# A change to a kernel

A Trainium2 kernel in raw Bass. Each change is traced through the code before it is run; then its result is given, and at the end why.

## The inputs

From the reference program:

~~~python
kernel_name = 'mk_gnn_resnorm_d4_gnn_r16_69f51c'
~~~

The reference program's inputs, by name, type and shape:

~~~text
x: float32 [6250, 128]
src: int32 [206250]
dst: int32 [206250]
edge_attr_16: float32 [206250, 16]
L0_gnn_W: float32 [128, 128]
L0_gnn_edge_w: float32 [16, 128]
L0_gnn_b: float32 [128]
L1_gnn_W_l: float32 [128, 128]
L1_gnn_b_l: float32 [128]
L1_gnn_W_r: float32 [128, 128]
L2_gnn_weight: float32 [128, 128]
L2_gnn_bias: float32 [128]
L3_gnn_gcn_w: float32 [128, 128]
L3_gnn_gcn_b: float32 [128]
L3_gnn_lin_w: float32 [128, 128]
L3_gnn_lin_b: float32 [128]
L3_gnn_gate_w: float32 [128, 128]
L3_gnn_gate_b: float32 [128]
L3_gnn_bn_gamma: float32 [128]
L3_gnn_bn_beta: float32 [128]
~~~

## The kernel

This version passes the check below. Parts that the changes do not touch are left out, as marked.

~~~python
from contextlib import ExitStack
import concourse.bass as bass
from concourse import mybir
F32 = mybir.dt.float32
F16 = mybir.dt.float16
I32 = mybir.dt.int32
ALU = mybir.AluOpType
ACT = mybir.ActivationFunctionType
AX = mybir.AxisListType
N = 6250
E = 206250
D = 128
ED = 16
P = 128
NB = -(-N // P)
NP = NB * P
T8 = 8
SN = 32
# ... lines 19 to 41 left out
BT = 7
NT = NB // BT
CH = 16
CN = CH * SN
NPAIR = NP // (2 * CN)
TAIL = NP - 2 * NPAIR * CN
SCALE = 1024.0
LAST = N - (NB - 1) * P
NCH = 2 * NPAIR + 1
XT_CUT = NT // 2 + 1
CB = CN // P
# ... lines 53 to 55 left out
NCK = NA // CHJ
# ... lines 57 to 62 left out
REDO_ROWS = 3 + 3 * NT
NJOB = NH - 2
(W_L0, W_L1, W_R1, W_L2, W_GCN, W_LIN, W_GATE) = range(7)
(B_L0, B_L1, B_L2, B_GCN, B_LIN, B_GATE, BN_GAMMA, BN_BETA) = range(8)
def in_loop_jobs():
    folds, turns, lins, sums = {}, {}, {}, {}
    done = [0] * NCK
    ready, to_turn, to_lin = [], [], []
# ... lines 71 to 92 left out
FOLDS, TURNS_X, LINS, SUMS, DONE = in_loop_jobs()
LAST_JOBS = [(NCK - 1, b, min(JB, LB - b)) for b in range(DONE[NCK - 1], LB, JB)] + [(NCK - 1, LB, NL)]
# ... lines 95 to 103 left out
def build(nc, xT_d, x_d, ea_d, src_d, dst_d, next_d, edges_d, firstq_d, first16_d, half_d, w_d, vec_d, out_d):
    ctx = ExitStack()
    with ctx:
        def sb(name, shape, dt=F32):
            return ctx.enter_context(nc.sbuf_tensor(name, shape, dt))
# ... lines 109 to 119 left out
        ones = sb("ones", [P, P])
        ident16 = sb("ident16", [P, P], F16)
        wts = sb("wts", [P, 7, D])
        vecs = sb("vecs", [P, 8, D])
# ... lines 124 to 164 left out
        first16_f = scratch[:, 2 * QN:2 * QN + NPB * FN].rearrange("p (b j) -> p b j", j=FN)
        at = [BIG[:, 0:CH * NB * SN], BIG[:, CH * NB * SN:]]
        yT = sb("yT", [P, YW])
        parts = yT[:, 0:NP].bitcast(F16).rearrange("p (b s f) -> p s b f", s=2, f=D)
        tmp = sb("tmp", [P, 5, BT * D])
        stage = tmp[:, 0:4, :].rearrange("p a b -> p (a b)")[:, 0:NB * SN].bitcast(F16).rearrange("p (h n) -> p h n", h=2)
        flat = tmp[:, :, :].rearrange("p a b -> p (a b)")
        xn = [tmp[:, k, :].rearrange("p (b f) -> p b f", f=D) for k in (0, 1)]
        xs = [tmp[:, k, :].rearrange("p (b f) -> p b f", f=D) for k in (2, 3)]
        xnT = tmp[:, 4, :].rearrange("p (b f) -> p b f", f=D)
        aggT, zpre, zT, gate = ([flat[:, (2 * k + c) * CN:(2 * k + c + 1) * CN] for c in range(2)] for k in range(4))
        bn_row = flat[:, 0:4 * D].rearrange("p (k f) -> p k f", f=D)
        less = flat[:, NB * SN:NB * SN + T]
        ring.append(flat[:, NB * SN:NB * SN + CHJ * JB * SN // 2].bitcast(F16))
        assert NB * SN + CHJ * JB * SN // 2 <= 4 * BT * D
        xn_l = flat[:, 0:NL * D].rearrange("p (b f) -> p b f", f=D)
        xnT_l = flat[:, NL * D:2 * NL * D]
        prep = flat[:, 4 * BT * D:4 * BT * D + 7 * P].rearrange("p (k e) -> p k e", e=P)
        hi_i = prep[:, 0, :].bitcast(I32)
        lo_key = prep[:, 1:3, :]
        key_raw, key_up = prep[:, 3, :], prep[:, 3, :]
        unused = prep[:, 4:7, :]
        g_deg = sb("g_deg", [P, 2, NB])
        fast_deg = sb("fast_deg", [P, 2, NB])
        small = sb("small", [P, 14, NB])
        deg, sdeg, scale_l1, src_l2, dst_l2, src_l3, dst_l3, self_l3 = (small[:, k, :] for k in range(8))
        roots = small[:, 8:11, :]
        on_l1, on_l2, on_l3 = (small[:, k, :] for k in range(11, 14))
        stats = sb("stats", [P, 2, BT, 6])
        mv_turn = sb("mv_turn", [P, 2, BT, 2])
        mean_var = sb("mean_var", [P, NB, 2])
        rstd = sb("rstd", [P, NB])
        shift = sb("shift", [P, NB])
# ... lines 198 to 203 stand in the diff
        before_16 = sb("before_16", [P, NPB])
        first_q = sb("first_q", [P, NPB], I32)
        first_edge = sb("first_edge", [P, NPB], I32)
        below = sb("below", [P, NPB, 3])
        pair_deg = sb("pair_deg", [P, NPB, 2])
        cols_key = sb("cols_key", [P, KW])
        cols_pf = sb("cols_pf", [P, P])
        cols = sb("cols", [P, P + KW], F16)
# ... lines 212 to 215 left out
        rows_d = nc.dram_tensor("rows", [NP, 2 * D], F16, kind="Internal").ap()
# ... lines 217 to 223 left out
        g_sum = at[1].bitcast(F32)[:, 0:NP]
        g_block = msg[:, 0, :]
        PB = ctx.enter_context(nc.psum_tensor("pb", [P, 8, 512], F32))
        s_in = {n: sem("in_" + n) for n in ("w", "edge_w", "xT0", "xT1", "vecs", "src", "edges", "firsts", "rows", "x")}
# ... lines 228 to 264 left out
        s_norm = sems("norm_", "sqrt recip ready")
        s_walk = {2: sems("walk2_", "xn0 xn1 xs0 xs1 hi0 hi1 lo yb0 yb1"),
                  3: sems("walk3_", "xn0 xn1 xs0 xs1 hi0 hi1 lo tp0 tp1 xnT lin y st0 st1"),
                  4: sems("walk4_", "xn0 xn1 st0 st1")}
        S = sems("dense_", "at0 at1 main0 main1 evac0 evac1 lin0 lin1 y0 y1 stats0 stats1")
        s_deg = sems("deg_", "pairs col root")
        s_gated = sems("gated_", "z0 z1 zt0 zt1 zts0 zts1 gate0 gate1 g0 g1 mix0 mix1")
        s_off = sem("fast_path_off_known")
        s_g = [sems("general0_", "in gathered0 place ew msg hot mm sum used done")] + 3 * [
            sems("general_", "table in gathered1 gathered2 gathered3 place msg hot mm sum used block lin done")]
        s_bn = sem("bn_dve")
        s_bn_pe = sem("bn_pe")
        s_bn_act = sem("bn_act")
        s_bn_pool = sem("bn_pool")
        s_x3 = sem("x3_back")
        block = ctx.enter_context(nc.Block())
        LAST_BANK = [0] + [(1, 4, 5)[i % 3] for i in range(NCK - 1)]
        def needs(q):
            return (min(CB * q + CB, NB) * P - 1) // CD + 1 if (min(CB * q + CB, NB) * P - 1) // CD < NCK - 1 else NCK - 1
# ... lines 284 to 291 left out
        def walk(eng, fn):
            with eng.Fori(0, NT // 2) as p:
                for s in range(2):
                    fn(2 * p + s, s, p)
            if NT % 2:
                fn(NT - 1, 0, NT // 2)
        def walk_ahead(eng, ahead, fn):
            assert NT % 2
            ahead(0, 0, 0)
            with eng.Fori(0, NT // 2) as p:
# ... lines 302 to 305 left out
            fn(NT - 1, 0, NT // 2)
        def of(k, c, p):
            return (k - 2) * (NPAIR + 1 - c) + p
        def job_bank(n):
            return PB[:, 2 + (n + 1) % 2, WIN:WIN + CD]
        def group(a, g):
            return a[:, GB * g:GB * g + GB, :]
        def piece_of(r, size):
            return ring[r][:, 0:CHJ * size * SN].rearrange("p (h n) -> p h n", h=CHJ)
        def blocks(a, t):
            return a[:, bass.ds(t * BT, BT), :]
        def chunks(eng, fn):
            with eng.Fori(0, NPAIR) as p:
# ... lines 319 to 325 stand in the diff
        def off(eng):
            eng.wait_ge(s_off, 12)
            return eng.value_load(off_i[0:1, 0:1], min_val=0, max_val=1)
        def general_sync(sp, k, g_off):
            g = s_g[k]
            before = max(k - 1, 0)
            with sp.If(g_off > 0):
                if k == 0:
                    sp.wait_ge(s_pe, NH + 1)
                    sp.wait_ge(s_msg, 2 * NH)
                else:
                    if k == 1:
                        sp.wait_ge(s_redo["dve"], REDO_ROWS + 5 * NT)
                    else:
                        sp.wait_ge(s_walk[k]["lo"], NT)
                    for part_of in range(2):
                        sp.dma_start(rows_d[:, part_of * D:part_of * D + D].rearrange("(b p) f -> p b f", p=P), parts_v[part_of]).then_inc(g["table"], 16)
                with sp.Fori(0, NH) as n:
                    sp.wait_ge(g["used"], before * NH + n)
                    sp.dma_start(g_src[:, :], src_d[:, bass.ds(n * T8, T8)]).then_inc(g["in"], 16)
                    sp.dma_start(g_dst[:, :], dst_d[:, bass.ds(n * T8, T8)]).then_inc(g["in"], 16)
                    if k == 0:
                        sp.dma_start(ea[:, 0, :], ea_d[bass.ds(n, 1), :, :].rearrange("o p n -> (o p) n")).then_inc(g["in"], 16)
                sp.wait_ge(g["done"], before + 1)
        def general_pool(pool, k, g_off):
            g = s_g[k]
            before = max(k - 1, 0)
            with pool.If(g_off > 0):
                if k > 0:
                    pool.wait_ge(g["table"], 32 * (before + 1))
                with pool.Fori(0, NH) as n:
                    pool.wait_ge(g["in"], before * NH * loads(k) + n * loads(k) + loads(k))
                    pool.sem_inc(s_seen, 1)
                    for t in range(T8):
                        nc.gpsimd.indirect_dma_start(g_rows[k][:, t, :], None, rows_d if k > 0 else xw_d,
                                                     bass.IndirectOffsetOnAxis(ap=g_src[:, t:t + 1], axis=0)).then_inc(g[f"gathered{k}"], 16)
        def loads(k):
            return 48 if k == 0 else 32
        def general_pe(pe, k, g_off):
            g = s_g[k]
            before = max(k - 1, 0)
            with pe.If(g_off > 0):
# ... lines 368 to 392 left out
                if k > 0:
                    with pe.Fori(0, NB) as b:
                        pe.wait_ge(g["block"], before * NB + b + 1)
                        pe.wait_ge(g["lin"], before * NB + b)
                        nc.tensor.matmul(PB[:, 4, 0:D], g_block, wts[:, WGT[k], :], start=True, stop=True).then_inc(g["mm"], 1)
                pe.wait_ge(g["done"], before + 1)
        def general_dve(v, k, g_off):
            g = s_g[k]
            before = max(k - 1, 0)
            with v.If(g_off > 0):
# ... lines 403 to 405 left out
                else:
                    if k == 1:
                        v.wait_ge(s_redo["dve"], REDO_ROWS + 5 * NT)
                    if k == 2:
                        for s in range(2):
                            v.wait_ge(s_walk[k][f"yb{s}"], TURNS[s])
                    if k == 3:
                        v.wait_ge(s_walk[k]["y"], 2 * NT)
                    nc.vector.memset(g_sum, 0.0)
                with v.Fori(0, NH) as n:
# ... lines 416 to 419 left out
                    nc.vector.tensor_scalar(g_pad[:, :], g_place[:, 0, :], float(N), float(4 * NP), ALU.is_ge, ALU.mult).then_inc(g["place"], 1)
                    v.wait_ge(g["place"], before * NH * (NB + 3) + n * (NB + 3) + 2)
                    nc.vector.tensor_tensor(g_place[:, 1, :], g_place[:, 1, :], g_pad[:, :], ALU.add).then_inc(g["place"], 1)
                    if k == 0:
                        v.wait_ge(g["ew"], n + 1)
                        v.wait_ge(g[f"gathered{k}"], n * (16 * T8) + 16 * T8)
                        for q in range(2):
                            nc.vector.tensor_tensor(msg[:, 4 * q:4 * q + 4, :], PB[:, q, :].rearrange("p (t f) -> p t f", f=D), g_rows[0][:, 4 * q:4 * q + 4, :], ALU.mult).then_inc(g["msg"], 1)
                    with v.Fori(0, NB) as b:
# ... lines 429 to 432 left out
                        else:
                            nc.vector.tensor_tensor(g_hot_src, cols_pf[:, :].unsqueeze(1).broadcast_to([P, T8, P]), g_place[:, 1, :].unsqueeze(2).broadcast_to([P, T8, P]), ALU.is_equal).then_inc(g["hot"], 1)
                        v.wait_ge(g["mm"], before * (NH + 1) * NB + n * NB + b + 1)
                        nc.vector.tensor_scalar(g_place[:, :, :], g_place[:, :, :], float(-P), None, ALU.add).then_inc(g["place"], 1)
                        v.wait_ge(g["sum"], before * NH * NB + n * NB + b)
                        if k == 0:
                            nc.vector.tensor_tensor(x[:, bass.ds(b, 1), :], x[:, bass.ds(b, 1), :], PB[:, 2:3, 0:D], ALU.add)
                            nc.vector.tensor_tensor(g_deg[:, :, bass.ds(b, 1)], g_deg[:, :, bass.ds(b, 1)], PB[:, 3, 0:2].unsqueeze(2), ALU.add).then_inc(g["sum"], 1)
                        else:
                            nc.vector.tensor_tensor(g_sum[:, bass.ds(b * P, P)], g_sum[:, bass.ds(b * P, P)], PB[:, 2, 0:P], ALU.add).then_inc(g["sum"], 1)
# ... lines 443 to 446 left out
                if k > 0:
                    with v.Fori(0, NB) as b:
                        v.wait_ge(g["mm"], before * (NH + 1) * NB + NH * NB + b)
                        nc.vector.tensor_copy(g_block, g_sum[:, bass.ds(b * P, P)]).then_inc(g["block"], 1)
                        v.wait_ge(g["mm"], before * (NH + 1) * NB + NH * NB + b + 1)
                        nc.vector.scalar_tensor_tensor(out=Y_OF[k][:, bass.ds(b, 1), :].rearrange("p o f -> p (o f)"), in0=PB[:, 4, 0:D], scalar=DST_SCALE[k][:, bass.ds(b, 1)],
                                                       in1=Y_OF[k][:, bass.ds(b, 1), :].rearrange("p o f -> p (o f)"), op0=ALU.mult, op1=ALU.add).then_inc(g["lin"], 1)
                    v.wait_ge(g["lin"], (before + 1) * NB)
                v.sem_inc(g["done"], 1)
        @block.sync
        def _(sp):
# ... lines 458 to 464 left out
            sp.dma_start(half_i, half_d.broadcast_to([P, NH])).then_inc(s_in["edges"], 16)
# ... lines 466 to 476 left out
            sp.dma_start(next_i, next_d).then_inc(s_in["rows"], 16)
# ... lines 478 to 490 left out
            with nc.allow_non_contiguous_dma(reason="6400 counts, once"):
                sp.dma_start(deg_d.rearrange("(b p a) -> p b a", p=P, a=2), pair_deg[:, :, :]).then_inc(s_degst, 16)
                sp.wait_ge(s_degst, 16)
                sp.dma_start(fast_deg[:, 1, :], deg_d[0:NP].rearrange("(b p) -> p b", p=P)).then_inc(s_degin, 16)
# ... lines 495 to 504 left out
            with sp.If(g_off > 0):
                sp.wait_ge(s_redo["dve"], 1)
                sp.dma_start(x[:, 0:NB - 1, :], x_d[0:(NB - 1) * P, :].rearrange("(b p) f -> p b f", p=P)).then_inc(s_redo["x"], 16)
                sp.dma_start(x[0:LAST, NB - 1, :], x_d[(NB - 1) * P:N, :]).then_inc(s_redo["x"], 16)
            general_sync(sp, 0, g_off)
            general_sync(sp, 1, g_off)
            for k in (2, 3):
                general_sync(sp, k, g_off)
                def load(p, cs, nb):
                    for c in cs:
                        sp.wait_ge(S[f"main{c}"], of(k, c, p))
                        nh = nb * P // SN
                        sp.dma_start(at_d_of(c, nh), at_d[bass.ds(2 * CH * p + CH * c, nh), :, :].rearrange("h p n -> p h n")).then_inc(S[f"at{c}"], 16)
# ... lines 518 to 520 left out
            for c in range(2):
                sp.wait_ge(S[f"main{c}"], of(4, c, 0))
                sp.wait_ge(s_walk[3][f"st{c}"], 16 * TURNS[c])
            sp.dma_start(x3b, x3_d.rearrange("(b p) f -> p b f", p=P)).then_inc(s_x3, 16)
            Wk = s_walk[4]
            def store(t, s, p):
                sp.wait_ge(Wk[f"xn{s}"], p + 1)
                if p is NT // 2 and s == 0:
                    sp.dma_start(out_d[t * BT * P:(NB - 1) * P, :].rearrange("(b p) f -> p b f", p=P), xn[s][:, 0:BT - 1, :]).then_inc(Wk[f"st{s}"], 16)
                    sp.dma_start(out_d[(NB - 1) * P:N, :], xn[s][0:LAST, BT - 1, :]).then_inc(Wk[f"st{s}"], 16)
                else:
                    sp.dma_start(out_d[bass.ds(t * (BT * P), BT * P), :].rearrange("(b p) f -> p b f", p=P), xn[s]).then_inc(Wk[f"st{s}"], 16)
            walk(sp, store)
            sp.wait_ge(Wk["st0"], 16 * (NT // 2 + 2 * (NT % 2)))
            sp.wait_ge(Wk["st1"], 16 * TURNS[1])
        @block.gpsimd
        def _(pool):
# ... lines 538 to 551 left out
            nc.gpsimd.memset(eps_ln[:, 3:4], 0.0)
            nc.gpsimd.iota(valid[:, :], [[0, 1]], base=0, channel_multiplier=1, allow_small_or_imprecise_dtypes=True).then_inc(s_const, 1)
            for b in range(NPB):
# ... lines 555 to 557 left out
                nc.gpsimd.indirect_dma_start(first16_i[:, b, :], None, first16_d,
                                             bass.IndirectOffsetOnAxis(ap=first_q[:, b:b + 1], axis=0)).then_inc(s_f16, 16)
            def slots_in(b):
# ... lines 561 to 563 left out
                nc.gpsimd.indirect_dma_start(slots[:, b % 2, :, :].rearrange("p e k -> p (e k)"), None, edges_d,
                                             bass.IndirectOffsetOnAxis(ap=first_edge[:, b:b + 1], axis=0)).then_inc(s_slot[b % 2], 16)
            pool.wait_ge(s_tab, 5)
            pool.wait_ge(s_rowxw, 2 * NT)
# ... lines 568 to 573 left out
            for n in range(NH):
# ... lines 575 to 577 left out
                for t in range(n * T8, min(n * T8 + T8, ET)):
                    nc.gpsimd.indirect_dma_start(gath[:, T8 * (n % NG) + t % T8, :], None, xw_d,
                                                 bass.IndirectOffsetOnAxis(ap=src_i[:, t:t + 1], axis=0)).then_inc(s_gath[n % NG], 16)
# ... lines 581 to 584 left out
            general_pool(pool, 1, g_off)
            for k, bias in ((2, B_L2), (3, None)):
                Wk = s_walk[k]
                def residual(t, s, p):
                    pool.wait_ge(Wk[f"xn{s}"], p + 1)
                    if k < 3:
                        nc.gpsimd.tensor_tensor(blocks(y, t), xn[s], vecs[:, bias, :].unsqueeze(1).broadcast_to([P, BT, D]), ALU.add).then_inc(Wk[f"yb{s}"], 1)
                    else:
# ... lines 593 to 600 stand in the diff
            nc.vector.tensor_copy(firstq_f, firstq_i).then_inc(s_tab, 1)
            v.wait_ge(s_const, 1)
            v.wait_ge(s_tab, 1)
            for b in range(NPB):
                if b >= 4:
                    v.wait_ge(s_cut, b - 3)
                last = nc.vector.tensor_scalar(less[:, b % 4 * QN:b % 4 * QN + QN - 1], firstq_f[:, 1:QN], pair_dst[:, b:b + 1], None, ALU.is_lt, ALU.add, accum_out=before_q[:, b:b + 1]).then_inc(s_cut, 1)
                if b % 5 == 4:
                    v.wait_ge(s_cut, b + 1)
                    nc.vector.tensor_scalar(first_q[:, b - 4:b + 1], before_q[:, b - 4:b + 1], float(FN), None, ALU.mult).then_inc(s_q, 1)
            v.wait_ge(s_in["w"], 32)
            nc.vector.tensor_copy(yT[:, :], bias_l0[:, 0:1].broadcast_to([P, YW]))
            v.wait_ge(s_in["edges"], 48)
            nc.vector.tensor_tensor(rel[:, :].rearrange("p (n t) -> p n t", t=T8), dst_i.rearrange("p (n t) -> p n t", t=T8),
                                    half_i.unsqueeze(2).broadcast_to([P, NH, T8]), ALU.subtract).then_inc(s_tab, 1)
            v.wait_ge(s_f16, 16 * NPB)
            nc.vector.tensor_tensor(first16_f[:, :, 1:FN], first16_i[:, :, 1:FN], pair_dst[:, :].unsqueeze(2).broadcast_to([P, NPB, FN - 1]), ALU.is_lt).then_inc(s_tab, 1)
            v.wait_ge(s_tab, 3)
            nc.vector.tensor_reduce(out=before_16[:, :], in_=first16_f[:, :, 1:FN], axis=AX.X, op=ALU.add).then_inc(s_tab, 1)
            v.wait_ge(s_tab, 4)
            nc.vector.scalar_tensor_tensor(out=before_16[:, :], in0=before_q[:, :], scalar=float(FN), in1=before_16[:, :], op0=ALU.mult, op1=ALU.add).then_inc(s_cut, 1)
            v.wait_ge(s_cut, NPB + 1)
            nc.vector.tensor_scalar(first_edge[:, :], before_16[:, :], float(2 * FE), None, ALU.mult).then_inc(s_tab, 1)
# ... lines 624 to 628 left out
            def window_hot(n):
                at_tile = T8 * (n % 2)
                nc.vector.tensor_tensor(hot_win[:, at_tile:at_tile + T8, :], cols_pf[:, 0:WIN].unsqueeze(1).broadcast_to([P, T8, WIN]),
                                        rel[:, n * T8:n * T8 + T8].unsqueeze(2).broadcast_to([P, T8, WIN]), ALU.is_equal).then_inc(s_hotw, 1)
            cuts = [NPB + 1]
            def cut_step(instruction):
                instruction.then_inc(s_cut, 1)
                cuts[0] += 1
            def split_slots(b):
# ... lines 638 to 648 left out
                nc.vector.tensor_scalar(lo_key[:, 1, :], key_up, float(KW), None, ALU.min).then_inc(s_prep, 1)
# ... lines 650 to 653 left out
            def hots(j):
# ... lines 655 to 661 left out
                nc.vector.tensor_tensor(hot_key[:, at_pair:at_pair + NPR, :], cols[:, P:P + KW].unsqueeze(1).broadcast_to([P, NPR, KW]),
                                        lokeyT[:, b % 3, P + c:P + c + NPR].unsqueeze(2).broadcast_to([P, NPR, KW]), ALU.is_equal).then_inc(s_hot, 1)
# ... lines 664 to 672 left out
            def job_out(m):
                bank = job_bank(m)
                if m in FOLDS:
                    g = FOLDS[m]
                    if g == 0:
                        v.wait_ge(s_in["x"], 32)
                        v.wait_ge(s_in["vecs"], 16)
# ... lines 680 to 682 left out
                elif m in LINS:
                    g = LINS[m]
                    nc.vector.tensor_tensor(group(x, g), bank[:, 0:GB * P].rearrange("p (b f) -> p b f", f=D), vecs[:, B_L1, :].unsqueeze(1).broadcast_to([P, GB, D]), ALU.add).then_inc(s_jev, 1)
# ... lines 686 to 693 left out
            def fold_shift(n):
                if n - 5 in FOLDS:
# ... lines 696 to 698 left out
                    nc.vector.scalar_tensor_tensor(out=shift[:, at_g], in0=mean_var[:, at_g, 0], scalar=-1.0, in1=rstd[:, at_g], op0=ALU.mult, op1=ALU.mult).then_inc(s_frs, 1)
            def fold_stats(n):
# ... lines 701 to 714 left out
                if n - 4 in FOLDS:
                    g = FOLDS[n - 4]
                    v.wait_ge(s_fsq, g + 1)
                    nc.vector.reciprocal(rstd[:, GB * g:GB * g + GB], rstd[:, GB * g:GB * g + GB]).then_inc(s_frs, 1)
                if n - 6 in FOLDS:
                    g = FOLDS[n - 6]
                    v.wait_ge(s_fhi, g + 1)
                    nc.vector.scalar_tensor_tensor(out=group(parts_v[1], g), in0=xn_g, scalar=SCALE, in1=group(parts_v[0], g), op0=ALU.mult, op1=ALU.subtract).then_inc(s_part, 1)
            window_hot(0)
            for n in range(NH):
                v.wait_ge(s_pe, n + 1)
                v.wait_ge(s_gath[n % NG], 16 * T8 * (n // NG) + 16 * min(T8, ET - n * T8))
                for q in range(2):
                    nc.vector.tensor_tensor(msg[:, T8 * (n % 2) + 4 * q:T8 * (n % 2) + 4 * q + 4, :], PB[:, q, :].rearrange("p (t f) -> p t f", f=D),
                                            gath[:, T8 * (n % NG) + 4 * q:T8 * (n % NG) + 4 * q + 4, :], ALU.mult).then_inc(s_msg, 1)
# ... lines 730 to 822 left out
            def y_out(q):
                nb = min(CB, NB - CB * q)
                v.wait_ge(s_ylin, q + 1)
                for b in range(nb):
                    row = x[:, CB * q + b, :]
                    last = nc.vector.scalar_tensor_tensor(out=row, in0=PB[:, 2 + q % 2, b * P:b * P + P], scalar=scale_l1[:, CB * q + b:CB * q + b + 1], in1=row, op0=ALU.mult, op1=ALU.add)
                last.then_inc(s_y, 1)
            def y_stats(q):
                nb = min(CB, NB - CB * q)
# ... lines 832 to 854 left out
            def redo_stats(done):
                for t in range(NT):
# ... lines 857 to 859 left out
                    v.wait_ge(s_redo["dve"], done + 2 * t + 1)
# ... lines 861 to 863 left out
                    v.wait_ge(s_redo["dve"], done + 2 * t + 2)
            def norm(k):
                v.wait_ge(s_norm["sqrt"], k - 1)
                nc.vector.reciprocal(rstd[:, :], rstd[:, :]).then_inc(s_norm["recip"], 1)
                v.wait_ge(s_norm["recip"], k - 1)
                nc.vector.scalar_tensor_tensor(out=shift[:, :], in0=mean_var[:, :, 0], scalar=-1.0, in1=rstd[:, :], op0=ALU.mult, op1=ALU.mult).then_inc(s_norm["ready"], 1)
            g_off = off(v)
            v.wait_ge(s_yst, 2 * NCH)
            with v.If(g_off > 0):
                nc.vector.memset(x[:, NB - 1, :], 0.0).then_inc(s_redo["dve"], 1)
                v.wait_ge(s_redo["x"], 32)
                for t in range(NT):
                    nc.vector.tensor_tensor(blocks(x, t), blocks(x, t), vecs[:, B_L0, :].unsqueeze(1).broadcast_to([P, BT, D]), ALU.add).then_inc(s_redo["dve"], 1)
                v.wait_ge(s_redo["dve"], 1 + NT)
            general_dve(v, 0, g_off)
            with v.If(g_off > 0):
                redo_stats(1 + NT)
                v.wait_ge(s_redo["act"], 1)
                nc.vector.reciprocal(rstd[:, :], rstd[:, :]).then_inc(s_redo["dve"], 1)
                v.wait_ge(s_redo["dve"], REDO_ROWS - 1)
                nc.vector.scalar_tensor_tensor(out=shift[:, :], in0=mean_var[:, :, 0], scalar=-1.0, in1=rstd[:, :], op0=ALU.mult, op1=ALU.mult).then_inc(s_redo["dve"], 1)
                for t in range(NT):
                    at_t = REDO_ROWS + 5 * t
                    v.wait_ge(s_redo["act"], 2 + 2 * t)
                    nc.vector.tensor_scalar(xs[0], xn[0], SCALE, None, ALU.mult).then_inc(s_redo["dve"], 1)
# ... lines 889 to 893 left out
                    nc.vector.tensor_tensor(blocks(parts_v[1], t), xs[0], blocks(parts_v[0], t), ALU.subtract).then_inc(s_redo["dve"], 1)
# ... lines 895 to 898 left out
                    v.wait_ge(s_redo["dve"], at_t + 4)
                    nc.vector.tensor_tensor(blocks(x, t), blocks(x, t), vecs[:, B_L1, :].unsqueeze(1).broadcast_to([P, BT, D]), ALU.add).then_inc(s_redo["dve"], 1)
# ... lines 901 to 904 left out
            for k in (2, 3):
                norm(k)
                Wk = s_walk[k]
                def scaled(t, s, p):
# ... lines 909 to 912 left out
                    nc.vector.tensor_tensor(xs[s], xn[s], SRC_SCALE[k][:, bass.ds(t * BT, BT)].unsqueeze(2).broadcast_to([P, BT, D]), ALU.mult).then_inc(Wk[f"xs{s}"], 1)
                def split(t, s, p):
# ... lines 915 to 921 left out
                    nc.vector.tensor_tensor(blocks(parts_v[1], t), xs[s], blocks(parts_v[0], t), ALU.subtract).then_inc(Wk["lo"], 1)
# ... lines 923 to 933 left out
                def dense(p, cs, nb):
                    at_block = [CB * (2 * p + c) for c in range(2)]
                    for c in cs:
                        v.wait_ge(S[f"lin{c}"], of(k, c, p + 1))
                        if k == 3:
                            v.wait_ge(s_gated[f"zt{c}"], p)
                            v.wait_ge(s_gated[f"mix{c}"], 5 * p)
                        for b in range(nb):
                            row = y[:, bass.ds(at_block[c] + b, 1), :].rearrange("p o f -> p (o f)")
                            last = nc.vector.scalar_tensor_tensor(out=zpre[c][:, b * P:b * P + P] if k == 3 else row, in0=PB[:, 4 + c, b * P:b * P + P],
                                                                  scalar=ON_SCALE[k][:, bass.ds(at_block[c] + b, 1)], in1=row, op0=ALU.mult, op1=ALU.add)
                        last.then_inc(S[f"y{c}"], 1)
                    if k == 3:
                        for c in cs:
                            n = nb * P
                            v.wait_ge(s_gated[f"gate{c}"], p + 1)
                            nc.vector.tensor_tensor(gate[c][:, 0:n].rearrange("p (b f) -> p b f", f=D), PB[:, 6 + c, 0:n].rearrange("p (b f) -> p b f", f=D),
                                                    vecs[:, B_GATE, :].unsqueeze(1).broadcast_to([P, nb, D]), ALU.add).then_inc(s_gated[f"mix{c}"], 1)
                    for c in cs:
                        if k < 3:
                            v.wait_ge(S[f"y{c}"], of(k, c, p + 1))
                            v.sem_inc(s_seen, 1)
                            for b in range(nb):
                                last = nc.vector.bn_stats(stats[:, c, b, :], y[:, bass.ds(at_block[c] + b, 1), :].rearrange("p o f -> p (o f)"))
                            last.then_inc(S[f"stats{c}"], 1)
                            v.wait_ge(S[f"stats{c}"], 3 * of(k, c, p) + 1)
                            v.sem_inc(s_seen, 1)
                            for b in range(nb):
                                last = nc.vector.bn_aggr(mv_turn[:, c, b, :], stats[:, c, b, :])
                            last.then_inc(S[f"stats{c}"], 1)
                            v.wait_ge(S[f"stats{c}"], 3 * of(k, c, p) + 2)
                            nc.vector.tensor_copy(mean_var[:, bass.ds(at_block[c], nb), :], mv_turn[:, c, 0:nb, :]).then_inc(S[f"stats{c}"], 1)
                        else:
                            n = nb * P
                            xl = x[:, bass.ds(at_block[c], nb), :].rearrange("p b f -> p (b f)")
                            v.wait_ge(s_gated[f"z{c}"], p + 1)
                            v.wait_ge(s_gated[f"zt{c}"], p + 1)
                            nc.vector.tensor_tensor(zpre[c][:, 0:n], zpre[c][:, 0:n], xl, ALU.subtract).then_inc(s_gated[f"mix{c}"], 1)
                            v.wait_ge(s_gated[f"mix{c}"], 5 * p + 2)
                            v.wait_ge(s_gated[f"g{c}"], p + 1)
                            nc.vector.tensor_tensor(zpre[c][:, 0:n], zpre[c][:, 0:n], gate[c][:, 0:n], ALU.mult).then_inc(s_gated[f"mix{c}"], 1)
                            v.wait_ge(s_gated[f"mix{c}"], 5 * p + 3)
                            nc.vector.tensor_tensor(zpre[c][:, 0:n], zpre[c][:, 0:n], xl, ALU.add).then_inc(s_gated[f"mix{c}"], 1)
                            v.wait_ge(s_gated[f"mix{c}"], 5 * p + 4)
                            nc.vector.tensor_scalar(xl, zpre[c][:, 0:n], 0.0, None, ALU.max).then_inc(s_gated[f"mix{c}"], 1)
                chunks(v, dense)
            step = [0]
# ... lines 981 to 1020 stand in the diff
            for t in range(NT):
                if t in (0, XT_CUT):
                    pe.wait_ge(s_in[f"xT{int(t > 0)}"], 16)
                for b in range(BT):
                    if b % 4 == 0 and t >= 2:
                        pe.wait_ge(s_rowev, 2 * (t - 2) + b // 4 + 1)
                    last = nc.tensor.matmul(PB[:, 2 * (t % 2) + b // 4, b % 4 * P:b % 4 * P + P], xT[:, (t * BT + b) * P:(t * BT + b + 1) * P], wts[:, W_L0, :], start=True, stop=True)
                    if b in (3, BT - 1):
# ... lines 1029 to 1046 left out
            def job(n):
# ... lines 1048 to 1055 left out
                elif n in TURNS_X:
# ... lines 1057 to 1059 left out
                elif n in LINS:
# ... lines 1061 to 1064 left out
                elif n in SUMS:
                    c, b0, size = SUMS[n]
                    i = JOB_AT[n]
                    pe.wait_ge(s_part, -(-(b0 + size) // GB))
# ... lines 1069 to 1090 left out
            pe.wait_ge(s_rowev, 2 * NT)
# ... lines 1092 to 1123 left out
            nc.tensor.matmul(PB[:, 7, 0:3 + NG1], ones[:, :], flags[:, :], start=True, stop=True).then_inc(s_off, 1)
            def last_piece(at_job):
                c, b0, size = LAST_JOBS[at_job]
# ... lines 1127 to 1130 left out
                pe.wait_ge(s_part, NG1 + int(b0 + size > LB))
# ... lines 1132 to 1140 left out
            def y_linear(q):
                nb = min(CB, NB - CB * q)
# ... lines 1143 to 1178 left out
            with pe.If(g_off > 0):
# ... lines 1180 to 1188 left out
                pe.wait_ge(s_redo["dve"], REDO_ROWS + 5 * NT)
            general_pe(pe, 1, g_off)
            pe.wait_ge(s_y, NCH)
            for k in (2, 3):
# ... lines 1193 to 1207 left out
                if k == 3:
                    walk_ahead(pe, turned, linear)
                    pe.wait_ge(Wk["lo"], NT)
                    pe.wait_ge(Wk["y"], 2 * NT)
                general_pe(pe, k, g_off)
                def dense(p, cs, nb, late=None):
                    n = nb * P
                    for c in cs:
                        pe.wait_ge(S[f"at{c}"], 16 * of(k, c, p + 1))
                        pe.wait_ge(S[f"evac{c}"], of(k, c, p))
                        if late and c == 0 and len(cs) == 1:
                            turned_z(*late)
                        for b in range(NB):
                            if late and c == len(cs) - 1 and b == NB // 4:
# ... lines 1222 to 1228 left out
                        if late and c == 0 and len(cs) == 2:
                            turned_z(*late)
                    for c in cs:
                        pe.wait_ge(S[f"evac{c}"], of(k, c, p + 1))
                        pe.wait_ge(S[f"y{c}"], of(k, c, p))
                        for b in range(nb):
                            last = nc.tensor.matmul(PB[:, 4 + c, b * P:b * P + P], aggT[c][:, b * P:b * P + P], wts[:, WGT[k], :], start=True, stop=True)
                        last.then_inc(S[f"lin{c}"], 1)
                def turned_z(p, cs, nb):
                    for c in cs:
                        pe.wait_ge(s_gated[f"z{c}"], p + 1)
                        pe.wait_ge(s_gated[f"zts{c}"], p)
                        for b in range(nb):
                            last = nc.tensor.transpose(PB[:, 2 + c, b * P:b * P + P], zpre[c][:, b * P:b * P + P], ident[:, :])
                        last.then_inc(s_gated[f"zt{c}"], 1)
                def gate_products(p, cs, nb):
                    for c in cs:
                        pe.wait_ge(s_gated[f"g{c}"], p)
                        pe.wait_ge(s_gated[f"zts{c}"], p + 1)
                        for b in range(nb):
                            last = nc.tensor.matmul(PB[:, 6 + c, b * P:b * P + P], zT[c][:, b * P:b * P + P], wts[:, W_GATE, :], start=True, stop=True)
                        last.then_inc(s_gated[f"gate{c}"], 1)
                if k < 3:
                    chunks(pe, dense)
                else:
                    dense(0, (0, 1), CB, late=None)
                    with pe.Fori(1, NPAIR) as p:
                        dense(p, (0, 1), CB, late=(p - 1, (0, 1), CB))
# ... lines 1257 to 1266 stand in the diff
                for q, nb in ((0, 4), (1, BT - 4)):
                    act.wait_ge(s_rowxw, 2 * t + q + 1)
                    if t >= 2 and q == 0:
                        act.wait_ge(s_rowst[t % 2], 16 * (t // 2))
                    nc.scalar.copy(xwS[:, T8 * (t % 2) + 4 * q:T8 * (t % 2) + 4 * q + nb, :], PB[:, 2 * (t % 2) + q, 0:nb * P].rearrange("p (b n) -> p b n", n=P)).then_inc(s_rowev, 1)
            act.wait_ge(s_const, 2)
            act.dma_start(x[:, 0:NB - 1, :], x_d[0:(NB - 1) * P, :].rearrange("(b p) f -> p b f", p=P)).then_inc(s_in["x"], 16)
            act.dma_start(x[0:LAST, NB - 1, :], x_d[(NB - 1) * P:N, :]).then_inc(s_in["x"], 16)
            act.dma_start(vecs[:, :, :], vec_d.broadcast_to([P, 8, D])).then_inc(s_in["vecs"], 16)
# ... lines 1276 to 1287 left out
            for n in range(NH):
# ... lines 1289 to 1302 left out
                if n - 4 in FOLDS:
                    g = FOLDS[n - 4]
                    act.wait_ge(s_fst, 2 * g + 2)
                    nc.scalar.activation(rstd[:, GB * g:GB * g + GB], mean_var[:, GB * g:GB * g + GB, 1], ACT.Sqrt, bias=eps_ln[:, 1:2]).then_inc(s_fsq, 1)
                if n - 5 in FOLDS:
# ... lines 1308 to 1312 left out
                    for b in range(GB):
                        last = nc.scalar.activation(xn_g[:, b, :], x[:, GB * g + b, :], ACT.Identity, scale=rstd[:, GB * g + b:GB * g + b + 1], bias=shift[:, GB * g + b:GB * g + b + 1])
# ... lines 1315 to 1320 left out
            nc.scalar.activation(rstd[:, LB:NB], mean_var[:, LB:NB, 1], ACT.Sqrt, bias=eps_ln[:, 1:2]).then_inc(s_lact, 1)
            act.wait_ge(s_lx, 5)
            for b in range(NL):
                last = nc.scalar.activation(xn_l[:, b, :], x[:, LB + b, :], ACT.Identity, scale=rstd[:, LB + b:LB + b + 1], bias=shift[:, LB + b:LB + b + 1])
            last.then_inc(s_lact, 1)
            act.wait_ge(s_lact, 2)
            nc.scalar.activation(parts_v[0][:, LB:NB, :], xn_l, ACT.Copy, scale=SCALE).then_inc(s_lact, 1)
            act.wait_ge(s_lpe, 2)
            nc.scalar.copy(xnT_l, PB[:, 3, 0:NL * P]).then_inc(s_lact, 1)
            act.wait_ge(s_deg["root"], 3)
            nc.scalar.activation(roots, roots, ACT.Sqrt).then_inc(s_deg["root"], 1)
# ... lines 1332 to 1339 stand in the diff
                nc.scalar.activation(rstd[:, :], mean_var[:, :, 1], ACT.Sqrt, bias=eps_ln[:, 1:2]).then_inc(s_norm["sqrt"], 1)
            def rows(k, t, s, p):
                Wk = s_walk[k]
                for n in {1: ("tp", "xs", "yb"), 2: ("xs", "yb"), 3: ("tp", "xs"), 4: ()}[k]:
                    act.wait_ge(Wk[f"{n}{s}"], p)
                if k >= 3:
                    act.wait_ge(Wk[f"st{s}"], 16 * p)
                for b in range(BT):
                    last = nc.scalar.activation(xn[s][:, b, :], BN_SRC[k][:, bass.ds(t * BT + b, 1), :].rearrange("p o f -> p (o f)"), ACT.Identity,
                                                scale=rstd[:, bass.ds(t * BT + b, 1)], bias=shift[:, bass.ds(t * BT + b, 1)])
                last.then_inc(Wk[f"xn{s}"], 1)
            g_off = off(act)
            with act.If(g_off > 0):
                act.wait_ge(s_redo["dve"], REDO_ROWS - 2)
                nc.scalar.activation(rstd[:, :], mean_var[:, :, 1], ACT.Sqrt, bias=eps_ln[:, 1:2]).then_inc(s_redo["act"], 1)
                for t in range(NT):
                    act.wait_ge(s_redo["dve"], REDO_ROWS + 5 * t)
                    for b in range(t * BT, t * BT + BT):
                        last = nc.scalar.activation(xn[0][:, b - t * BT, :], x[:, b, :], ACT.Identity, scale=rstd[:, b:b + 1], bias=shift[:, b:b + 1])
                    last.then_inc(s_redo["act"], 1)
                    act.wait_ge(s_redo["dve"], REDO_ROWS + 5 * t + 1)
                    nc.scalar.copy(blocks(parts_v[0], t), xs[0]).then_inc(s_redo["act"], 1)
                act.wait_ge(s_deg["root"], 13)
                nc.scalar.activation(roots, roots, ACT.Sqrt).then_inc(s_deg["root"], 1)
                act.wait_ge(s_redo["dve"], REDO_ROWS + 5 * NT + 2 * NT)
            for k in (2, 3):
                Wk = s_walk[k]
                norm(k)
                act.wait_ge(s_norm["ready"], k - 1)
                def high_part(t, s, p):
                    act.wait_ge(Wk[f"xs{s}"], p + 1)
                    nc.scalar.copy(blocks(parts_v[0], t), xs[s]).then_inc(Wk[f"hi{s}"], 1)
                walk_ahead(act, lambda t, s, p: rows(k, t, s, p), high_part)
                act.wait_ge(Wk["lo"], NT)
# ... lines 1374 to 1378 left out
                def dense(p, cs, nb):
                    n = nb * P
                    for c in cs:
# ... lines 1382 to 1384 left out
                    if k == 3:
                        for c in cs:
                            act.wait_ge(S[f"y{c}"], of(k, c, p + 1))
                            nc.scalar.activation(zpre[c][:, 0:n], zpre[c][:, 0:n], ACT.Tanh).then_inc(s_gated[f"z{c}"], 1)
                        for c in cs:
                            act.wait_ge(s_gated[f"zt{c}"], p + 1)
                            act.wait_ge(s_gated[f"gate{c}"], p)
                            nc.scalar.copy(zT[c][:, 0:n], PB[:, 2 + c, 0:n]).then_inc(s_gated[f"zts{c}"], 1)
                        for c in cs:
                            act.wait_ge(s_gated[f"gate{c}"], p + 1)
# ... lines 1395 to 1407 stand in the diff
    xT = np.zeros((D, NP), np.float32)
    xT[:, :N] = x.T
    src = np.zeros(T * P, np.int32)
    src[:E] = a["src"]
    dst = np.full(T * P, NP, np.int32)
    dst[:E] = a["dst"]
    edges = np.zeros((T * P + P, 2), np.int32)
    edges[:E, 0] = a["src"]
# ... lines 1416 to 1430 left out
    return {
# ... lines 1432 to 1436 left out
        "in_next": np.ascontiguousarray(np.append(dst[1:], NP).astype(np.int32).reshape(T, P).T),
# ... lines 1438 to 1454 left out
~~~

## The check

Each version is built for the chip and then run in the instruction-level simulator with its race detector on. The run must end, and the outputs must be finite and agree with the reference within bounds. A version can fail by a data race, a semaphore race, a deadlock, NaN or inf, wrong values, a read of memory that it has not written, or a refusal by the build. The simulator fills memory that was never written with NaN and refuses most reads of bytes that still belong to an earlier tile. The race detector takes semaphore waits and drains, with what follows from them, as order. Queue order serves between TensorE's matmuls and transposes, except in the row-tile case below; on another engine it does not order a compute instruction's write after an earlier compute instruction's read, whatever the distance. It also counts as data races, when nothing orders them, two engines on one PSUM bank and 32-partition quadrant, reads included; two matmuls from different row tiles of one tiling mode into one bank and quadrant; and two Pool instructions in which different Q7 cores both read or both write the same 16 partitions, the cores being counted from each operand's start partition. A wait on an engine's compute instruction covers its earlier compute instructions. Most reads of SBUF or PSUM bytes last written under another tensor's name are refused, padding included.

## Change 1, to the kernel above

~~~diff
--- before.py
+++ after.py
@@ -198,6 +198,7 @@
         bias_l0 = sb("bias_l0", [P, 1])
         eps_ln = sb("eps_ln", [P, 4])
         valid = sb("valid", [P, 1])
+        low_rows = sb("low_rows", [P, 1])
         pair_dst = sb("pair_dst", [P, NPB])
         pair_key = sb("pair_key", [P, NPB])
         before_q = sb("before_q", [P, NPB])
@@ -319,7 +320,12 @@
                 fn(p, (0, 1), CB)
             fn(NPAIR, (0,), TAIL // P)
         big32 = BIG[:, :].bitcast(F32)
-        sq = big32[:, 0:NP].rearrange("p (b f) -> p b f", f=D)
+        off_pivot = wts[:, 0:4, :]
+        twice_1, lane_rows = wts[:, 0:2, :], wts[:, 2:4, :]
+        sum_1 = vecs[:, 0:2, :]
+        sum_2 = flat[:, 8 * CN:8 * CN + 2 * D].rearrange("p (k f) -> p k f", f=D)
+        POOL_ALL = 2 + 6 * 2 * NPAIR + 5 + 1
+        aggr_at, shift_at = [], []
         x3b = big32[:, NP:2 * NP].rearrange("p (b f) -> p b f", f=D)
         xT = y_room[:, 0:NB, :].rearrange("p b f -> p (b f)")
         xwS = gath
@@ -593,8 +599,37 @@
                         pool.dma_start(x3_d[bass.ds(t * (BT * P), BT * P), :].rearrange("(b p) f -> p b f", p=P), xn[s]).then_inc(Wk[f"st{s}"], 16)
                 walk(pool, residual)
                 general_pool(pool, k, g_off)
-            pool.wait_ge(s_x3, 16)
-            nc.gpsimd.tensor_tensor(x3b, x3b, vecs[:, BN_BETA, :].unsqueeze(1).broadcast_to([P, NB, D]), ALU.add).then_inc(s_bn_pool, 1)
+            pool.wait_ge(s_walk[3]["y"], 2 * NT)
+            nc.gpsimd.memset(sum_1, 0.0)
+            nc.gpsimd.memset(sum_2, 0.0)
+            nc.gpsimd.tensor_scalar(valid[:, :], valid[:, :], float(LAST), None, ALU.is_lt).then_inc(s_bn_pool, 1)
+            pool.wait_ge(s_bn_pool, 1)
+            nc.gpsimd.tensor_scalar(low_rows[:, :], valid[:, :], float(NB // 2), None, ALU.add).then_inc(s_bn_pool, 1)
+            pool.wait_ge(s_bn_pool, 2)
+            def moments(p, cs, nb):
+                for c in cs:
+                    done = 2 + 6 * (2 * p + c)
+                    n = min(2, nb)
+                    pool.wait_ge(s_gated[f"mix{c}"], 5 * p + 5)
+                    for h in range(0, nb, 2):
+                        last = nc.gpsimd.tensor_tensor(off_pivot[:, h:h + n, :], x[:, bass.ds(CB * (2 * p + c) + h, n), :], x[:, 0:n, :], ALU.subtract)
+                    last.then_inc(s_bn_pool, 1)
+                    pool.wait_ge(s_bn_pool, done + 1)
+                    if nb == 1:
+                        nc.gpsimd.tensor_scalar(off_pivot[:, 0:1, :], off_pivot[:, 0:1, :], valid[:, :], None, ALU.mult).then_inc(s_bn_pool, 1)
+                        pool.wait_ge(s_bn_pool, done + 2)
+                        done += 1
+                    for k, total in enumerate((sum_1, sum_2)):
+                        for h in range(0, nb, 2):
+                            nc.gpsimd.tensor_tensor(total[:, 0:n, :], total[:, 0:n, :], off_pivot[:, h:h + n, :], ALU.add).then_inc(s_bn_pool, 1)
+                            done += 1
+                            pool.wait_ge(s_bn_pool, done + 1)
+                        if k == 0:
+                            nc.gpsimd.tensor_tensor(off_pivot[:, 0:nb, :], off_pivot[:, 0:nb, :], off_pivot[:, 0:nb, :], ALU.mult).then_inc(s_bn_pool, 1)
+                            done += 1
+                            pool.wait_ge(s_bn_pool, done + 1)
+            chunks(pool, moments)
+            nc.gpsimd.tensor_scalar(off_pivot[:, 0:2, :], sum_1, 2.0, None, ALU.mult).then_inc(s_bn_pool, 1)
         @block.vector
         def _(v):
             v.wait_ge(s_in["firsts"], 16)
@@ -981,40 +1016,62 @@
             def bn(instruction):
                 instruction.then_inc(s_bn, 1)
                 step[0] += 1
-            for c in range(2):
-                v.wait_ge(s_gated[f"mix{c}"], 5 * (NPAIR + 1 - c))
-            bn(nc.vector.tensor_scalar(valid[:, :], valid[:, :], float(LAST), None, ALU.is_lt))
-            v.wait_ge(s_bn, 1)
-            bn(nc.vector.tensor_scalar(x[:, NB - 1, :], x[:, NB - 1, :], valid[:, :], None, ALU.mult))
-            v.wait_ge(s_bn, 2)
-            bn(nc.vector.tensor_reduce(out=bn_row[:, 0, :], in_=x[:, :, :].rearrange("p b f -> p f b"), axis=AX.X, op=ALU.add))
+            def bn_at(instruction):
+                bn(instruction)
+                return step[0]
+            mean, k_row, b_row = bn_row[:, 0, :], bn_row[:, 3, :], bn_row[:, 1, :]
+            v.wait_ge(s_bn_pool, POOL_ALL)
+            for h, rows_of in enumerate((low_rows[:, :], float(NB // 2))):
+                last = nc.vector.scalar_tensor_tensor(out=lane_rows[:, h, :], in0=x[:, h, :], scalar=rows_of, in1=sum_1[:, h, :], op0=ALU.mult, op1=ALU.add)
+            bn(last)
             v.wait_ge(s_bn_pe, 1)
-            bn(nc.vector.tensor_scalar(bn_row[:, 1, :], PB[:, 0, 0:D], 1.0 / N, None, ALU.mult))
+            bn(nc.vector.tensor_scalar(mean, PB[:, 0, 0:D], 1.0 / N, None, ALU.mult))
+            bn(nc.vector.scalar_tensor_tensor(out=lane_rows, in0=PB[:, 0, 0:D].unsqueeze(1).broadcast_to([P, 2, D]), scalar=1.0 / N, in1=x[:, 0:2, :], op0=ALU.mult, op1=ALU.subtract))
+            v.wait_ge(s_bn, 3)
+            for h, rows_of in enumerate((low_rows[:, :], float(NB // 2))):
+                last = nc.vector.scalar_tensor_tensor(out=twice_1[:, h, :], in0=lane_rows[:, h, :], scalar=rows_of, in1=twice_1[:, h, :], op0=ALU.mult, op1=ALU.subtract)
+            bn(last)
             v.wait_ge(s_bn, 4)
-            bn(nc.vector.tensor_tensor(y[:, :, :], x[:, :, :], bn_row[:, 1, :].unsqueeze(1).broadcast_to([P, NB, D]), ALU.subtract))
+            bn(nc.vector.tensor_tensor(twice_1, twice_1, lane_rows, ALU.mult))
             v.wait_ge(s_bn, 5)
-            bn(nc.vector.tensor_scalar(y[:, NB - 1, :], y[:, NB - 1, :], valid[:, :], None, ALU.mult))
+            bn(nc.vector.tensor_tensor(twice_1, twice_1, sum_2, ALU.add))
             v.wait_ge(s_bn_act, 1)
-            bn(nc.vector.tensor_reduce(out=bn_row[:, 2, :], in_=sq.rearrange("p b f -> p f b"), axis=AX.X, op=ALU.add))
-            v.wait_ge(s_bn_act, 2)
-            bn(nc.vector.reciprocal(bn_row[:, 3, :], bn_row[:, 3, :]))
+            bn(nc.vector.reciprocal(k_row, k_row))
+            v.wait_ge(s_bn, 7)
+            bn(nc.vector.tensor_tensor(k_row, k_row, vecs[:, BN_GAMMA, :], ALU.mult))
             v.wait_ge(s_bn, 8)
-            bn(nc.vector.tensor_tensor(bn_row[:, 3, :], bn_row[:, 3, :], vecs[:, BN_GAMMA, :], ALU.mult))
+            bn(nc.vector.tensor_tensor(b_row, mean, k_row, ALU.mult))
             v.wait_ge(s_bn, 9)
-            bn(nc.vector.tensor_tensor(y[:, :, :], y[:, :, :], bn_row[:, 3, :].unsqueeze(1).broadcast_to([P, NB, D]), ALU.mult))
+            bn(nc.vector.tensor_tensor(b_row, vecs[:, BN_BETA, :], b_row, ALU.subtract))
             v.wait_ge(s_bn, 10)
-            v.wait_ge(s_bn_pool, 1)
-            bn(nc.vector.tensor_tensor(y[:, :, :], y[:, :, :], x3b, ALU.add))
-            v.wait_ge(s_bn, 11)
-            for b0 in range(0, NB, BT):
-                for b in range(BT):
-                    last = nc.vector.bn_stats(stats[:, b0 // BT % 2, b, :], y[:, b0 + b, :])
-                bn(last)
-                v.wait_ge(s_bn, step[0])
-                for b in range(BT):
-                    last = nc.vector.bn_aggr(mean_var[:, b0 + b, :], stats[:, b0 // BT % 2, b, :])
-            bn(last)
-            norm(4)
+            v.wait_ge(s_x3, 16)
+            def wide(row):
+                return row.unsqueeze(1).broadcast_to([P, BT, D])
+            scaled_at, sum_at = [], []
+            for t in range(NT + 2):
+                at_t = slice((t - 2) * BT, (t - 1) * BT)
+                if t < NT:
+                    nc.vector.tensor_tensor(blocks(y, t), blocks(x, t), wide(k_row), ALU.mult)
+                    scaled_at.append(bn_at(nc.vector.tensor_tensor(blocks(x3b, t), blocks(x3b, t), wide(b_row), ALU.add)))
+                if t >= 2:
+                    v.wait_ge(s_bn_act, t)
+                    recip_at = bn_at(nc.vector.reciprocal(rstd[:, at_t], rstd[:, at_t]))
+                if 1 <= t <= NT:
+                    v.wait_ge(s_bn, sum_at[t - 1])
+                    for b in range(BT):
+                        last = nc.vector.bn_stats(stats[:, t % 2, b, :], y[:, (t - 1) * BT + b, :])
+                    stats_at = bn_at(last)
+                if t >= 2:
+                    v.wait_ge(s_bn, recip_at)
+                    shift_at.append(bn_at(nc.vector.scalar_tensor_tensor(out=shift[:, at_t], in0=mean_var[:, at_t, 0], scalar=-1.0, in1=rstd[:, at_t], op0=ALU.mult, op1=ALU.mult)))
+                if t < NT:
+                    v.wait_ge(s_bn, scaled_at[t])
+                    sum_at.append(bn_at(nc.vector.tensor_tensor(blocks(y, t), blocks(y, t), blocks(x3b, t), ALU.add)))
+                if 1 <= t <= NT:
+                    v.wait_ge(s_bn, stats_at)
+                    for b in range(BT):
+                        last = nc.vector.bn_aggr(mean_var[:, (t - 1) * BT + b, :], stats[:, t % 2, b, :])
+                    aggr_at.append(bn_at(last))
         @block.tensor
         def _(pe):
             pe.wait_ge(s_in["w"], 32)
@@ -1257,10 +1314,12 @@
                     dense(NPAIR, (0,), TAIL // P, late=(NPAIR - 1, (0, 1), CB))
                     turned_z(NPAIR, (0,), TAIL // P)
                     gate_products(NPAIR, (0,), TAIL // P)
-            pe.wait_ge(s_bn, 3)
-            nc.tensor.matmul(PB[:, 0, 0:D], ones[:, :], bn_row[:, 0, :], start=True, stop=True).then_inc(s_bn_pe, 1)
-            pe.wait_ge(s_bn, 7)
-            nc.tensor.matmul(PB[:, 1, 0:D], ones[:, :], bn_row[:, 2, :], start=True, stop=True).then_inc(s_bn_pe, 1)
+            pe.wait_ge(s_bn, 1)
+            nc.tensor.matmul(PB[:, 0, 0:D], ones[:, :], lane_rows[:, 0, :], start=True, stop=False)
+            nc.tensor.matmul(PB[:, 0, 0:D], ones[:, :], lane_rows[:, 1, :], start=False, stop=True).then_inc(s_bn_pe, 1)
+            pe.wait_ge(s_bn, 6)
+            nc.tensor.matmul(PB[:, 1, 0:D], ones[:, :], twice_1[:, 0, :], start=True, stop=False)
+            nc.tensor.matmul(PB[:, 1, 0:D], ones[:, :], twice_1[:, 1, :], start=False, stop=True).then_inc(s_bn_pe, 1)
         @block.scalar
         def _(act):
             for t in range(NT):
@@ -1332,8 +1391,6 @@
             def norm(k):
                 if k == 2:
                     act.wait_ge(s_yst, 2 * NCH)
-                elif k == 4:
-                    act.wait_ge(s_bn, 11 + NT + 1)
                 else:
                     for c in range(2):
                         act.wait_ge(S[f"stats{c}"], 3 * of(k, c, 0))
@@ -1395,13 +1452,14 @@
                             act.wait_ge(s_gated[f"mix{c}"], 5 * p + 1)
                             nc.scalar.activation(gate[c][:, 0:n], gate[c][:, 0:n], ACT.Sigmoid).then_inc(s_gated[f"g{c}"], 1)
                 chunks(act, dense)
-            act.wait_ge(s_bn, 6)
-            nc.scalar.activation(sq, y[:, :, :], ACT.Square).then_inc(s_bn_act, 1)
             act.wait_ge(s_bn_pe, 2)
             nc.scalar.activation(bn_row[:, 3, :], PB[:, 1, 0:D], ACT.Sqrt, scale=1.0 / N, bias=eps_ln[:, 1:2]).then_inc(s_bn_act, 1)
-            norm(4)
-            act.wait_ge(s_norm["ready"], 3)
-            walk(act, lambda t, s, p: rows(4, t, s, p))
+            for t in range(NT):
+                at_t = slice(t * BT, t * BT + BT)
+                act.wait_ge(s_bn, aggr_at[t])
+                nc.scalar.activation(rstd[:, at_t], mean_var[:, at_t, 1], ACT.Sqrt, bias=eps_ln[:, 1:2]).then_inc(s_bn_act, 1)
+                act.wait_ge(s_bn, shift_at[t])
+                rows(4, t, t % 2, t // 2)
 def layout(a):
     import numpy as np
     x = np.asarray(a["x"])
~~~

### Trace

1. The diff, hunk by hunk.
- Hunk 1 adds `low_rows` [P, 1].
- Hunk 2 drops `sq`. It adds the aliases `off_pivot` (wts 0:4), `twice_1` (wts 0:2), `lane_rows` (wts 2:4), `sum_1` (vecs 0:2), `sum_2` (flat) and `POOL_ALL`, plus the lists `aggr_at` and `shift_at`.
- Hunk 3 (Pool) replaces the beta add on x3b by running moments of x, counted on `s_bn_pool`.
- Hunk 4 (Vector) rewrites the batch norm using `bn_row`, PSUM banks 0 and 1 and `s_bn`. It then pipelines scaling, statistics and normalisation over turns t.
- Hunk 5 (PE) makes two accumulating pairs, in banks 0 and 1, waiting on `s_bn` 1 and 6.
- Hunks 6 and 7 (ACT) drop the Square and `norm(4)`, and interleave a per-turn Sqrt with `rows(4, ...)`.

2. Constants: NB = 49, NP = 6272, BT = 7, NT = 7, CN = 512, NPAIR = 6, TAIL = 128, CB = 4, LAST = 106. `POOL_ALL` = 2 + 72 + 5 + 1 = 80. A full chunk increments once for the subtractions, twice for sum_1, once for the square and twice for sum_2, which is 6. The tail with nb = 1 gives subtract, mask, sum, square, sum, which is 5. The two opening scalars and the final doubling give 80 in all. The count agrees.

3. Do the Pool waits match inside the loop? For p = 0, c = 0, `done` is 2. The subtraction makes 3 and the wait is 3; the increments then go 4, 5, 6, 7, 8 and each is waited for. For p = 3, c = 1, `done` is 44 and the chunk ends at 50. The tail has `done` = 74: 75, 76 (waited as `done + 2`), 77, 78, 79. The doubling makes 80. Every in-place update waits for the previous one, so write-after-read on `off_pivot` is closed as well.

4. Is the data read by Pool final? `pool.wait_ge(s_gated[f"mix{c}"], 5 * p + 5)` matches the fifth mix increment, the `ALU.max` into x. The pivots x[:, 0:2] belong to chunk p = 0, c = 0, whose wait comes first. Block parity matches: blocks start at 4(2p + c) + h with h even. Rows per lane are 24 + valid for even blocks and 24 for odd ones, which is right for 49 blocks with 106 valid lanes in the last. The operands are SBUF only, so the Trainium skill's rule that GpSimd cannot touch PSUM is respected.

5. Are the borrowed bytes free? vecs 0:2 are B_L0 and B_L1, and wts 0:4 end at W_L2. Pool starts after `s_walk[3]["y"]` reaches 14, and the printed readers of those rows belong to earlier layers. The walk uses W_LIN, and the gate uses W_GATE. `sum_2` is flat 4096:4352, above gate[1], which ends at 4096. It shares xnT (3584:4480), whose linear reads are over once y has been evacuated. The scratch homes used on the general path are left out, so no claim is made there. `valid` was last written by the iota before `s_const`, which Vector waited for.

6. The algebra. With pivot r, count n, S1 and S2: `lane_rows` = n·r + S1 is summed over lanes into bank 0. Then d = mean − r, and `twice_1` = (n·d − 2·S1)·d + S2 is the sum of (x − mean)². This is correct. Steps on `s_bn`: lane_rows 1, mean 2, d 3, then 4, 5, 6; reciprocal 7, gamma 8, product 9, b_row 10. PE waits on 1 and 6. Step 3 overwrites `lane_rows` only after `s_bn_pe` 1. Each bank's first matmul has `start=True` and its second `start=False`, one group at a time. This closes.

7. Can the pipeline deadlock? ACT's Sqrt of turn 0 waits for `aggr_at[0]`, issued at Vector t = 1, and makes `s_bn_act` 2. Vector at t = 2 waits for 2, then issues `shift_at[0]`. ACT then runs `rows(4, 0, 0, 0)` and waits for `aggr_at[1]`, issued at the end of Vector t = 2. Vector at t = 3 waits for 3. At t = 8 the wait is for 8 = 1 + 7. No cycle exists. The lists are filled by the vector block, which precedes the scalar one.

8. `stats[:, t % 2]` is rewritten two turns later. The wait on `sum_at` at t + 2 names an instruction issued after the aggregation at t, so the reuse is ordered. Each block of y is summed before its statistics by `v.wait_ge(s_bn, sum_at[t - 1])`.

9. Where do the coefficient rows live while ACT normalises? `bn_row = flat[:, 0:4 * D]` is flat 0:512, so `b_row` is flat 128:256 and `k_row` is flat 384:512. `xn` is `tmp[:, k, :]` for k in (0, 1), so xn[0] is flat 0:896. These overlap. The old code had finished every use of `bn_row` before `norm(4)`, and `rows(4, ...)` waited for `s_norm["ready"]` 3. Both are gone.

10. What orders the new accesses? ACT after `act.wait_ge(s_bn, shift_at[0])` executes `rows(4, 0, 0, 0)`. For k = 4 the tuple is `()`, and the `st0` wait is for 0. Its activations for b = 1 and b = 3 write flat 128:256 and 384:512. Vector issues `shift_at[0]` in turn t = 2. In turn t = 3 it begins with `nc.vector.tensor_tensor(blocks(y, t), blocks(x, t), wide(k_row), ALU.mult)` and the addition of `wide(b_row)`. Before those reads Vector has waited for `s_bn_act` 2 only, which is the Sqrt preceding the rows; `v.wait_ge(s_bn_act, t)` for t = 3 comes after them. ACT's wait names a turn 2 instruction, so it does not cover turn 3 reads. Nothing orders the two sides in either direction.

11. Turn t = 4 is worse in value. The wait for `s_bn_act` 3 in turn 3 names ACT's second Sqrt, issued after the whole of rows for turn 0. Thus turns 4, 5 and 6 read normalised output in place of `k_row` and `b_row` on every schedule. The values stay finite, but y is wrong for those blocks.

12. Remaining places: `v.wait_ge(s_x3, 16)` precedes the first use of x3b. ACT reads bank 1 after both of its matmuls, and Vector reads bank 0 only, so no bank is shared. The unmasked x pad lanes reach only pad rows, which the store omits.

13. Weighing. The counts, the moments and the PSUM use hold. The fault is the overlap of `bn_row` with xn[0] now that normalisation overlaps scaling. The unordered pair at turn 3 is met first and exists on every schedule for the race detector. The wrong coefficients of turns 4 to 6 follow it. The forecast is a data race in SBUF between ACT's write of xn[0] and Vector's reads of `k_row` and `b_row`.

Verdict before the run: it fails with a data race (chance of passing: 3 in 100).

### Result

The version failed with a data race.

~~~text
RaceCondition: Single-core race (core 0)
WRITE(tmp) without proper synchronization with prior op READ(tmp) which is DVE instruction #2375, but this WRITE is only synchronized with DVE instructions through #2365.
Prior Instruction I-14879 : DVE TensorTensor out=[dt.float32@big_set+8960:[[25088, 128], [1, 896]]] in=[dt.float32@big_set+8960:[[25088, 128], [1, 896]], dt.float32@tmp_set+128:[[4480, 128], [0, 7], [1, 128]]] op=AluOpType.add  update:S[bn_dve]++1
Current Instruction I-28873 : ACT Activation out=[dt.float32@tmp_set+128:[[4480, 128], [1, 128]]] in=[dt.float32@y_set+128:[[6400, 128], [1, 128]], dt.float32@shift_set+1:[[49, 128], [1, 1]], dt.float32@rstd_set+1:[[49, 128], [1, 1]], 0] func=ActivationFunctionType.Identity 
~~~

## Trying a fix

Step 10 of the trace found this fault. Current I-28873 is the `rows(4, 0, 0, 0)` activation for b = 1, writing `tmp` 128:256. Prior I-14879, DVE #2375, is turn 3's addition of `wide(b_row)`; ACT's wait covers only #2365, the turn 2 `shift_at[0]` instruction.

~~~diff
--- before.py
+++ after.py
@@ -174,5 +174,5 @@
         xnT = tmp[:, 4, :].rearrange("p (b f) -> p b f", f=D)
         aggT, zpre, zT, gate = ([flat[:, (2 * k + c) * CN:(2 * k + c + 1) * CN] for c in range(2)] for k in range(4))
-        bn_row = flat[:, 0:4 * D].rearrange("p (k f) -> p k f", f=D)
+        bn_row = flat[:, 4 * CN:4 * CN + 4 * D].rearrange("p (k f) -> p k f", f=D)
         less = flat[:, NB * SN:NB * SN + T]
         ring.append(flat[:, NB * SN:NB * SN + CHJ * JB * SN // 2].bitcast(F16))
~~~

The rows move to flat 2048:2560, the former `zT[0]`, above both `xn` buffers (0:1792) and below `sum_2` (4096). PE's last reads of `zT[0]` precede its bank 0 matmuls, so `s_bn_pe` 1 and 2 order the new writes by DVE and ACT. No count or space changes. This also cures the wrong coefficients of turns 4 to 6. What remains is a left-out user of those bytes, or a later fault in the turns that the race hid. Chance of passing: 90 in 100.

The patched version passed the check.

The run confirms that the pair no longer meets on the same bytes and that nothing the race hid fails the simulator check; the patched version was not run on a chip. The patch cures the fault by separating the bytes. It adds no wait and gives up no part of the change: scaling, statistics and normalisation still overlap. The single edit was tested alone. No other printed place needs mending; the forecast's left-out user of those bytes did not show.

## Why change 1 failed

The rule is that a write must be ordered, by waits and what follows from them, after an earlier read of the same bytes on another engine. It comes from the message and the check. In the kernel before change 1, `norm(4)` and the wait for `s_norm["ready"]` 3 put every use of `bn_row` before the rows.

A chip would be harmed too (not run): the turn 3 wait for `s_bn_act` 3 follows all of the rows of turn 0, so turns 4 to 6 would scale by normalised output. The Trainium skill says that the engines synchronise only through semaphores.

The trace in hindsight. Steps 9 and 10 decided the case, and they hold. Recounts hold as well: `POOL_ALL` is 2 + 72 + 5 + 1 = 80, and the turn 8 wait is 8 = 1 + 7. Step 11's wrong values were not reached by the run, but follow from the code; in the patched version they cannot arise that way, since the rows moved. Step 1 is wrong in a detail: Vector's new code reads PSUM bank 0 only, as step 12 says, and it is ACT that reads bank 1. Step 5's "The walk uses W_LIN" is a guess, because the walk's matmul lines are left out. The patched version keeps the moments, the algebra, the borrowed `wts` and `vecs` rows and the wait chain, so its result settles those doubts for the simulator only, and only on the path that it ran.

To carry over. When a phase barrier is removed so that a later stage overlaps an earlier one, list every alias of the shared scratch and check that rows still read in the loop do not lie in buffers the later stage writes, unless waits put those writes after the last of those reads.
